# A change to a kernel

A Trainium2 kernel in Tile for eight cores. Each change is traced through the code before it is run; then its result is given, and at the end why.

## The inputs

From the reference program:

~~~python
kernel_name = 'mk_prb_d1_jaxref_r8_8d8976'
~~~

The reference program's inputs, by name, type and shape, before any split over the cores:

~~~text
L0_attn_x: bfloat16 [16, 256, 128]
L0_attn_Wq: bfloat16 [1024, 128]
L0_attn_Wk: bfloat16 [1024, 128]
L0_attn_Wv: bfloat16 [1024, 128]
L0_attn_Wa: bfloat16 [1024, 128]
L0_attn_ba: bfloat16 [1024]
L0_attn_Wb: bfloat16 [16, 128]
L0_attn_bb: bfloat16 [16]
L0_attn_Wg: bfloat16 [16, 128]
L0_attn_bg: bfloat16 [16]
L0_attn_WaR: bfloat16 [1024, 128]
L0_attn_baR: bfloat16 [1024]
L0_attn_Wo: bfloat16 [128, 1024]
L0_attn_ln_w: bfloat16 [128]
L0_attn_ln_b: bfloat16 [128]
L0_ffn_w1_w: bfloat16 [512, 128]
L0_ffn_w1_s: bfloat16 [512]
L0_ffn_w2_w: bfloat16 [512, 128]
L0_ffn_w2_s: bfloat16 [512]
L0_ffn_h1_w: bfloat16 [512, 512]
L0_ffn_h1_s: bfloat16 [512]
L0_ffn_h2_w: bfloat16 [512, 512]
L0_ffn_h2_s: bfloat16 [512]
L0_ffn_w3_w: bfloat16 [128, 512]
L0_ffn_w3_s: bfloat16 [128]
~~~

## The kernel

This version passes the check below.

~~~python
import numpy as np
import ml_dtypes
from contextlib import ExitStack
from concourse import mybir
ACT = mybir.ActivationFunctionType
ALU = mybir.AluOpType
BF = mybir.dt.bfloat16
F32 = mybir.dt.float32
LA_MAX = 220.0
def input_shard_spec():
    return {"L0_attn_x": (("core_a", "core_b", "hbm"), None, None)}
def _consts():
    i = np.arange(128)
    blk = i // 32
    same = (blk[:, None] == blk[None, :])
    tri = same * ((i[:, None] <= i[None, :]).astype(np.float32) - (i[:, None] % 32 <= 15).astype(np.float32))
    mid = ((blk[:, None] == np.arange(4)[None, :]) & (i[:, None] % 32 <= 15)).astype(np.float32)
    mid = np.concatenate([mid, np.zeros((128, 4), np.float32)], 1)
    s = (i % 32)[:, None]
    t = np.arange(32)[None, :]
    d = -(s < t).astype(np.float32)
    p = (s < t).astype(np.float32)
    q = (s <= t).astype(np.float32)
    i32 = (s == t).astype(np.float32)
    seln = np.zeros((128, 8, 32), np.float32)
    selb = np.zeros((128, 8, 128), np.float32)
    for hp in range(8):
        for par in range(2):
            seln[64 * par:64 * par + 64, hp, 2 * hp + par] = 1.0
            for ty in range(3):
                selb[32 * ty + 2 * hp + par, hp, 64 * par:64 * par + 64] = (-0.5, -1.0, -1.0)[ty]
    par = (blk[:, None] % 2 == np.arange(2)[None, :]).astype(np.float32)
    parts = [("par", par), ("ident", np.eye(128, dtype=np.float32)), ("trin", -tri), ("tria", tri), ("mid", mid),
             ("m96", np.concatenate([d, p, q], 1)), ("m64", np.concatenate([d, q], 1)), ("i32", i32),
             ("seln", seln.reshape(128, -1)), ("selb", selb.reshape(128, -1))]
    off, o = {}, 0
    for n, a in parts:
        off[n] = (o, o + a.shape[1])
        o += a.shape[1]
    return np.concatenate([a for _, a in parts], 1), off
def kernel(tc, ins, outs):
    nc = tc.nc
    V, S, G, T = nc.vector, nc.scalar, nc.gpsimd, nc.tensor
    I = {k[3:]: v for k, v in ins.items()}
    out = outs[0]
    with ExitStack() as es:
        c1 = es.enter_context(tc.sbuf_pool(name="c1", bufs=1))
        w2 = es.enter_context(tc.sbuf_pool(name="w2", bufs=2))
        wc = es.enter_context(tc.sbuf_pool(name="wc", bufs=2))
        pg = es.enter_context(tc.psum_pool(name="pg", bufs=8))
        def ps(dt=F32):
            return pg.tile([128, 512 if dt == F32 else 1024], dt, name="ps", tag="ps")
        def mm(o, l, r, start=True, stop=True):
            return T.matmul(o, l, r, start=start, stop=stop, skip_group_check=True)
        def act(o, i, f, **kw):
            return S.activation(o, i, f, **kw)
        def cp(eng, o, i):
            if eng is S:
                S.copy(o, i)
            else:
                V.tensor_copy(out=o, in_=i)
        def tt(o, a, b, op, eng=V):
            eng.tensor_tensor(out=o, in0=a, in1=b, op=op)
        S.preload_act_table_set("natural_log_exp_and_others")
        xt = c1.tile([128, 4, 128], BF, name="xt")
        for hf in range(2):
            nc.sync.dma_start(out=xt[:, 2 * hf:2 * hf + 2, :], in_=I["attn_x"][:, hf * 128:(hf + 1) * 128, :].rearrange("b t d -> t b d"))
        carr, off = _consts()
        ct = nc.inline_tensor(carr.astype(ml_dtypes.bfloat16), name="kconsts")
        cst = c1.tile([128, carr.shape[1]], BF, name="cst")
        nsm = off["trin"][0]
        nc.sync.dma_start(out=cst[:, :nsm], in_=ct[:, :nsm])
        wn = {}
        wnA = w2.tile([128, 4, 8, 128], BF, name="wnA", tag="Ai", bufs=1)
        wnB = w2.tile([128, 2, 8, 128], BF, name="wnB", tag="AA", bufs=1)
        for i, n in enumerate(("Wk", "Wa", "WaR", "Wq")):
            wn[n] = wnA[:, i]
        for i, n in enumerate(("Wv", "Wo")):
            wn[n] = wnB[:, i]
        def wload(n, eng):
            eng.dma_start(out=wn[n], in_=I["attn_" + n][:, :].rearrange("(r p) d -> p r d", p=128))
        wload("Wk", nc.sync)
        wload("Wa", nc.sync)
        nc.sync.dma_start(out=cst[:, nsm:], in_=ct[:, nsm:])
        barow = c1.tile([128, 1024], BF, name="barow")
        ones = c1.tile([128, 2, 128], BF, name="ones")
        bgb = c1.tile([128, 1], BF, name="bgb")
        bgn = c1.tile([32, 128], BF, name="bgn")
        V.memset(bgb[:], 0.0)
        V.memset(ones[:], 0.0)
        V.memset(ones[0:1, 0, :], 1.0)
        V.memset(ones[32:33, 1, :], 1.0)
        V.memset(barow[:], 0.0)
        lnwb = c1.tile([128, 2], BF, name="lnwb")
        G.dma_start(out=lnwb[:, 0:1], in_=I["attn_ln_w"][:].rearrange("(p o) -> p o", o=1))
        G.dma_start(out=lnwb[:, 1:2], in_=I["attn_ln_b"][:].rearrange("(p o) -> p o", o=1))
        G.dma_start(out=barow[0:1, :], in_=I["attn_ba"][:].rearrange("(o p) -> o p", o=1))
        G.dma_start(out=bgb[32:48, :], in_=I["attn_bb"][:].rearrange("(p o) -> p o", o=1))
        G.dma_start(out=bgb[64:80, :], in_=I["attn_bg"][:].rearrange("(p o) -> p o", o=1))
        G.dma_start(out=bgn[0:16, :], in_=I["attn_Wb"][:, :])
        G.dma_start(out=bgn[16:32, :], in_=I["attn_Wg"][:, :])
        G.dma_start(out=barow[32:33, :], in_=I["attn_baR"][:].rearrange("(o p) -> o p", o=1))
        wload("WaR", G)
        wload("Wq", G)
        wload("Wv", G)
        G.dma_start(out=wn["Wo"], in_=I["attn_Wo"][:, :].rearrange("p (r d) -> p r d", r=8))
        def C(n):
            return cst[:, off[n][0]:off[n][1]]
        ident, trin, tria = C("ident"), C("trin"), C("tria")
        midm = C("mid")[:, 0:4]
        m96, m64, i32 = C("m96"), C("m64"), C("i32")
        seln = C("seln").rearrange("p (h m) -> p h m", h=8)
        def bc(m, n):
            return m.unsqueeze(1).to_broadcast([128, n, m.shape[1]])
        epst = c1.tile([128, 1], F32, name="epst")
        V.memset(epst[:], 1e-5)
        st = c1.tile([128, 4, 6], F32, name="st")
        mv = c1.tile([128, 4, 2], F32, name="mv")
        for k in range(4):
            V.bn_stats(out=st[:, k, :], in_=xt[:, k, :])
            V.bn_aggr(out=mv[:, k, :], in_=st[:, k, :])
        rs = c1.tile([128, 4, 4], F32, name="rs")
        act(rs[:, :, 0], mv[:, :, 1], ACT.Ln, bias=epst[:])
        act(rs[:, :, 0], rs[:, :, 0], ACT.Exp, scale=-0.5)
        tt(rs[:, :, 1], rs[:, :, 0], rs[:, :, 0], ALU.mult)
        tt(rs[:, :, 1], rs[:, :, 1], mv[:, :, 1], ALU.mult)
        act(rs[:, :, 2], rs[:, :, 1], ACT.Ln, bias=epst[:])
        act(rs[:, :, 2], rs[:, :, 2], ACT.Exp, scale=-0.5)
        tt(rs[:, :, 3], rs[:, :, 2], rs[:, :, 0], ALU.mult)
        xn2 = c1.tile([128, 4, 128], BF, name="xn2")
        for k in range(4):
            V.tensor_scalar(out=xn2[:, k, :], in0=xt[:, k, :], scalar1=mv[:, k, 0:1], scalar2=rs[:, k, 3:4], op0=ALU.subtract, op1=ALU.mult)
        lnf = c1.tile([128, 2], F32, name="lnf")
        V.tensor_copy(out=lnf[:], in_=lnwb[:])
        xn2T = c1.tile([128, 512], BF, name="xn2T")
        p_ = ps(BF)
        for k in range(4):
            T.transpose(p_[:, k * 128:(k + 1) * 128], xn2[:, k, :], ident)
        V.tensor_scalar(out=xn2T[:], in0=p_[:, 0:512], scalar1=lnf[:, 0:1], scalar2=lnf[:, 1:2], op0=ALU.mult, op1=ALU.add)
        Fh = c1.tile([96, 4, 256], BF, name="Fh")
        G.memset(Fh[:], 0.0)
        nbg = c1.tile([128, 1], F32, name="nbg")
        lnbias = c1.tile([128, 1], F32, name="lnbias")
        V.memset(lnbias[0:32, :], 0.0)
        V.memset(lnbias[32:64, :], 1.0)
        V.memset(lnbias[64:128, :], 1.0)
        bgT = c1.tile([128, 2, 32], BF, name="bgT")
        V.memset(bgT[:], 0.0)
        def trans(dst, blocks, eng):
            p_ = ps(BF)
            for i, bl in enumerate(blocks):
                T.transpose(p_[:, i * 128:(i + 1) * 128], bl, ident)
            cp(eng, dst, p_[:, 0:128 * len(blocks)])
        WT = {}
        def wtrans(n, eng):
            WT[n] = c1.tile([128, 1024], BF, name="T" + n)
            trans(WT[n][:], [wn[n][:, r, :] for r in range(8)], eng)
        wtrans("Wk", S)
        wtrans("Wa", V)
        par = c1.tile([128, 2], F32, name="par")
        V.tensor_copy(out=par[:], in_=C("par"))
        wtrans("WaR", S)
        p_ = ps(BF)
        T.transpose(p_[:, 0:32], bgn[:], ident[0:32, 0:32])
        V.tensor_copy(out=bgT[:, :, 0:16], in_=p_[:, 0:32].rearrange("p (t h) -> p t h", t=2))
        G.tensor_scalar(out=nbg[:], in0=bgb[:], scalar1=-1.0, scalar2=None, op0=ALU.mult)
        Vt, Us, Ur, Ss, Sr, oT = {}, {}, {}, {}, {}, {}
        fsc = c1.tile([128, 2, 8, 2, 8], F32, name="fsc")
        H = [dict(), dict()]
        def alloc(hf):
            d = H[hf]
            d["KPQ"] = w2.tile([128, 8, 8, 96], BF, name="KPQ", tag="KPQ")
            d["KQR"] = w2.tile([128, 8, 8, 64], BF, name="KQR", tag="KQR")
            d["KnT"] = [w2.tile([128, 8, 4, 64], BF, name=f"KnT{s}", tag=f"KnT{s}") for s in range(2)]
            d["Gpq"] = w2.tile([128, 32, 96], BF, name="Gpq", tag="Gpq")
            d["Gqr"] = w2.tile([128, 32, 64], BF, name="Gqr", tag="Gqr")
            d["MT"] = [w2.tile([128, 32, 64], BF, name=f"MT{s}", tag=f"MT{s}") for s in range(2)]
        def phaseA(hf):
            d = H[hf]
            alloc(hf)
            n0 = hf * 256
            xs = xn2T[:, n0:n0 + 256]
            kb = w2.tile([128, 8, 256], BF, name="kb", tag="kb", bufs=1)
            qb = w2.tile([128, 8, 256], BF, name="qb", tag="qb", bufs=1)
            sp = w2.tile([128, 2, 2, 1024], BF, name="sp", tag="sp", bufs=1)
            def proj(dst, W, eng):
                for h2 in range(4):
                    p_ = ps()
                    for j in range(2):
                        mm(p_[:, j * 256:(j + 1) * 256], WT[W][:, (2 * h2 + j) * 128:(2 * h2 + j + 1) * 128], xs)
                    cp(eng, dst[:, 2 * h2:2 * h2 + 2, :], p_[:].rearrange("p (j n) -> p j n", j=2))
                    yield
            def alpha(si, W):
                for b in range(2):
                    ea = sp[:, si, b, :]
                    for j in range(2):
                        p_ = ps()
                        mm(p_[:], ones[:, si, :], barow[:, j * 512:(j + 1) * 512], start=True, stop=False)
                        mm(p_[:], xn2T[:, n0 + b * 128:n0 + (b + 1) * 128], WT[W][:, j * 512:(j + 1) * 512], start=False, stop=True)
                        act(sp[:, si, b, j * 512:(j + 1) * 512], p_[:], ACT.Exp, scale=-1.0)
                        yield
                    V.tensor_scalar(out=ea, in0=ea, scalar1=LA_MAX, scalar2=None, op0=ALU.min)
                    act(ea, ea, ACT.Ln, bias=1.0)
            yield from proj(kb, "Wk", V)
            yield from alpha(0, "Wa")
            k2 = w2.tile([128, 8, 256], BF, name="k2", tag="tmp", bufs=1)
            tt(k2[:], kb[:], kb[:], ALU.mult)
            p_ = ps()
            mm(p_[32:64, 0:256], bgT[:, 0, :], xs)
            mm(p_[64:96, 0:256], bgT[:, 1, :], xs)
            for hp in range(8):
                mm(p_[0:32, 0:256], seln[:, hp, :], k2[:, hp, :], start=hp == 0, stop=hp == 7)
            E = w2.tile([96, 256], F32, name="E", tag="E", bufs=1)
            act(E[32:64, :], p_[32:64, 0:256], ACT.Exp, scale=-1.0, bias=nbg[32:64, :])
            act(E[64:96, :], p_[64:96, 0:256], ACT.Exp, scale=-1.0, bias=nbg[64:96, :])
            V.tensor_scalar(out=E[0:32, :], in0=p_[0:32, 0:256], scalar1=1e-24, scalar2=None, op0=ALU.max)
            V.tensor_scalar(out=E[:], in0=E[:], scalar1=1e30, scalar2=None, op0=ALU.min)
            F = w2.tile([96, 256], F32, name="F", tag="F", bufs=1)
            act(F[:], E[:], ACT.Ln, bias=lnbias[0:96, :])
            for ty in range(3):
                r3 = slice(32 * ty, 32 * ty + 32)
                V.tensor_copy(out=Fh[r3, ty, :], in_=F[r3, :])
            tt(Fh[0:32, 3, :], F[0:32, :], Fh[0:32, 0, :], ALU.subtract)
            yield
            if hf == 0:
                wtrans("Wq", V)
                wtrans("Wv", V)
                wtrans("Wo", S)
                yield
            yield from alpha(1, "WaR")
            rnb = w2.tile([128, 8, 256], BF, name="rnb", tag="tmp", bufs=1)
            def sb(hp):
                return C("selb")[0:96, hp * 128:(hp + 1) * 128]
            for h2 in range(4):
                p_ = ps()
                for j in range(2):
                    mm(p_[:, j * 256:(j + 1) * 256], sb(2 * h2 + j), Fh[:, 0, :], start=True, stop=False)
                    mm(p_[:, j * 256:(j + 1) * 256], sb(2 * h2 + j), Fh[:, 3, :], start=False, stop=True)
                act(rnb[:, 2 * h2:2 * h2 + 2, :], p_[:].rearrange("p (j n) -> p j n", j=2), ACT.Exp)
                yield
            kh = kb
            tt(kh[:], kb[:], rnb[:], ALU.mult)
            yield from proj(qb, "Wq", S)
            AA = w2.tile([128, 2, 8, 8, 34], BF, name="AA", tag="AA", bufs=1)
            Ai = w2.tile([128, 2, 2, 8, 128], BF, name="Ai", tag="Ai", bufs=1)
            d["Kn"] = Kn = [Ai[:, s] for s in range(2)]
            KPQ, KQR = d["KPQ"], d["KQR"]
            pm = ps()
            pmv = pm[:, 0:128].rearrange("p (s h j) -> p s h j", s=2, h=8)
            for si in range(2):
                for hp in range(8):
                    for b in range(2):
                        mm(pmv[:, si, hp, b * 4:(b + 1) * 4], sp[:, si, b, hp * 128:(hp + 1) * 128], midm)
            RN = w2.tile([128, 2, 8, 2, 4], F32, name="RN", tag="RN")
            d["RN"] = RN
            act(AA[:, :, :, :, 1], pmv, ACT.Exp)
            act(RN[:].rearrange("p s h b c -> p s h (b c)"), pmv, ACT.Exp, scale=-1.0)
            yield
            kx = [None, None]
            for g in range(2):
                hs = slice(4 * g, 4 * g + 4)
                for hp in range(4 * g, 4 * g + 4):
                    pd = ps()
                    pdv = pd[:].rearrange("p (s n) -> p s n", s=2)
                    for si in range(2):
                        for b in range(2):
                            mm(pdv[:, si, b * 128:(b + 1) * 128], sp[:, si, b, hp * 128:(hp + 1) * 128], trin)
                    act(AA[:, :, hp, :, 2:34], pdv.rearrange("p s (j t) -> p s j t", j=8), ACT.Exp)
                    yield
                    pn = ps()
                    pnv = pn[:].rearrange("p (s n) -> p s n", s=2)
                    for si in range(2):
                        mm(pnv[:, si, :], sb(hp), Fh[:, 1 + si, :], start=si == 0, stop=False)
                    for si in range(2):
                        for b in range(2):
                            mm(pnv[:, si, b * 128:(b + 1) * 128], sp[:, si, b, hp * 128:(hp + 1) * 128], tria, start=False, stop=True)
                    act(Ai[:, :, :, hp, :], pnv.rearrange("p s (b n) -> p s b n", b=2), ACT.Exp)
                    yield
                khv = kh[:, hs, :].rearrange("p h (j t) -> p h j t", j=8)
                qv = qb[:, hs, :].rearrange("p h (j t) -> p h j t", j=8)
                def av(si, o):
                    return AA[:, si, hs, :, o:o + 32]
                tt(KPQ[:, hs, :, 0:32], khv, av(0, 2), ALU.mult)
                for si in range(2):
                    for b in range(2):
                        tt(Kn[si][:, b, hs], kh[:, hs, b * 128:(b + 1) * 128], Kn[si][:, b, hs], ALU.mult)
                    if si == 0:
                        tt(KQR[:, hs, :, 0:32], khv, av(1, 2), ALU.mult)
                tt(KPQ[:, hs, :, 32:64], khv, av(0, 1), ALU.mult, G)
                tt(KPQ[:, hs, :, 64:96], qv, av(0, 2), ALU.mult, V if g or hf == 0 else G)
                tt(KQR[:, hs, :, 32:64], qv, av(1, 2), ALU.mult, V if g == 0 or hf == 0 else G)
                d["ready", g] = True
                yield
            fv = fsc[:, :, :, :, 4 * hf:4 * hf + 4]
            for si in range(2):
                A33 = AA[:, si].rearrange("p h (b c) x -> p h b c x", b=2)
                tt(fv[:, si, :, :, 0:3], A33[:, :, :, 0:3, 33], RN[:, si, :, :, 1:4], ALU.mult)
                if hf == 0:
                    V.tensor_copy(out=fsc[:, si, :, :, 3], in_=A33[:, :, :, 3, 33])
            Vn = w2.tile([128, 2, 2, 512], BF, name="Vn", tag="sp", bufs=1)
            wv = WT["Wv"][:].rearrange("k (h p i) -> k h p i", h=8, p=2)
            for b in range(2):
                for p in range(2):
                    p_ = ps()
                    mm(p_[:].rearrange("p (h i) -> p h i", h=8), xn2T[:, n0 + b * 128:n0 + b * 128 + 128], wv[:, :, p, :])
                    cp(V if p else S, Vn[:, b, p, :], p_[:])
                yield
            for cc in range(4):
                v_ = Vt[4 * hf + cc] = wc.tile([128, 512], BF, name="Vt", tag="Vt", bufs=5)
                for p in range(2):
                    for b in range(2):
                        y = 2 * b + p
                        nc.sync.dma_start(out=v_[32 * y:32 * y + 32, :], in_=Vn[32 * cc:32 * cc + 32, b, p, :])
            for si in range(2):
                kx = w2.tile([128, 2, 8, 128], BF, name="kx", tag="tmp", bufs=1)
                kt = d["KnT"][si]
                for b in range(2):
                    trans(kx[:, b].rearrange("p h n -> p (h n)"), [Kn[si][:, b, hp, :] for hp in range(8)], S)
                    for cc in range(4):
                        for p in range(2):
                            y = 2 * b + p
                            nc.sync.dma_start(out=kt[32 * y:32 * y + 32, :, cc, :], in_=kx[32 * cc:32 * cc + 32, b, :, 64 * p:64 * p + 64])
                    yield
        YP = [(2 * b + p, p, b) for p in range(2) for b in range(2)]
        def inv(hf, si, g):
            d = H[hf]
            us = range(16 * g, 16 * g + 16)
            gs = slice(16 * g, 16 * g + 16)
            kn = d["Kn"][si]
            rhs = (d["KPQ"], d["KQR"])[si]
            tg = f"{si}{g}"
            gt, n, mask = ((d["Gpq"], 96, m96), (d["Gqr"], 64, m64))[si]
            G_ = gt[:, gs, :]
            per = 4 if si == 0 else 8
            PB = wc.tile([128, 16, 64], BF, name="PB", tag="PB" + tg, bufs=1)
            PM = wc.tile([128, 16, 64], BF, name="PM", tag="PM" + tg, bufs=1)
            for u0 in range(0, 16, per):
                p_ = ps()
                pv = p_[:, 0:per * n].rearrange("p (u n) -> p u n", n=n)
                for u in range(u0, u0 + per):
                    hp, cc = 4 * g + u // 4, u % 4
                    for y, p, b in YP:
                        mm(pv[32 * y:32 * y + 32, u - u0, :], kn[64 * p:64 * p + 64, b, hp, cc * 32:cc * 32 + 32],
                           rhs[64 * p:64 * p + 64, hp, b * 4 + cc, 0:n])
                tt(G_[:, u0:u0 + per, :], pv, bc(mask, per), ALU.mult)
                yield
            def pair(dst, src):
                V.tensor_scalar(out=dst[:, :, 0:32], in0=src, scalar1=par[:, 0:1], scalar2=None, op0=ALU.mult)
                act(dst[:, :, 32:64], src, ACT.Copy, scale=par[:, 1:2])
            def ptile():
                return wc.tile([128, 16, 32], BF, name="P", tag="P", bufs=2)
            def transp(src):
                P = ptile()
                V.transpose(out=P[:], in_=src)
                for i in range(2):
                    V.tensor_scalar(out=PB[:, :, 32 * i:32 * i + 32], in0=P[:], scalar1=par[:, i:i + 1], scalar2=None, op0=ALU.mult)
            PT0 = G_[:, :, 0:32]
            fl = "p u n -> p (u n)"
            transp(PT0)
            tt(PM[:, :, 32:64], PT0, bc(i32, 16), ALU.add)
            yield
            def addm(o, m):
                for b in range(2):
                    q = slice(64 * b, 64 * b + 64)
                    mm(o[q], ident[q, 64 * b:64 * b + 64], m[q], start=False)
            def sq(rhs_, n, u0=0, nu=16):
                pv = ps()[:, 0:nu * n].rearrange("p (u n) -> p u n", n=n)
                for u in range(u0, u0 + nu):
                    for b in range(2):
                        q = slice(64 * b, 64 * b + 64)
                        mm(pv[q, u - u0, :], PB[q, u, :], rhs_[q, u, :], start=u == u0, stop=False)
                return pv
            pv = sq(PT0, 32)
            cp(S, PM[:, :, 0:32], pv)
            transp(PM[:, :, 0:32])
            yield
            for k in range(3):
                for u0 in (0, 8):
                    us_ = slice(u0, u0 + 8)
                    pv = sq(PM, 64, u0, 8)
                    addm(pv[:, :, 32:64], PM[:, us_, 32:64])
                    cp(S, PM[:, us_, :], pv)
                transp(PM[:, :, 0:32])
                yield
            pv = sq(PM[:, :, 32:64], 32)
            addm(pv, PM[:, :, 32:64])
            pair(d["MT"][si][:, gs, :], pv)
            yield
        rr = {}
        def link(c, si):
            hf, cc = c // 4, c % 4
            d = H[hf]
            K = (d["KPQ"], d["KQR"])[si]
            Sh = (Ss, Sr)[si]
            Uh = (Us, Ur)[si]
            if c == 4:
                for b in range(2):
                    sv = Sh[4][b][:].rearrange("p (h i) -> p h i", h=8)
                    tt(sv, sv, d["RN"][:, si, :, b, 0].unsqueeze(2).to_broadcast([128, 8, 64]), ALU.mult)
            src = Vt[c][:] if si == 0 else rr[c][:]
            if c > 0:
                px = ps()
                for hp in range(8):
                    for y, p, b in YP:
                        mm(px[32 * y:32 * y + 32, hp * 64:(hp + 1) * 64], K[64 * p:64 * p + 64, hp, b * 4 + cc, 0:32],
                           Sh[c][b][64 * p:64 * p + 64, hp * 64:(hp + 1) * 64])
                rhs = wc.tile([128, 512], BF, name="rhs", tag=f"rhs{si}", bufs=1)
                tt(rhs[:], src, px[:], ALU.subtract)
                rh = rhs[:]
                yield
            else:
                rh = src
            pu = ps()
            U = Uh[c] = wc.tile([128, 512], BF, name=f"U{si}", tag=f"U{si}", bufs=2)
            for hp in range(8):
                for b in range(2):
                    q = slice(64 * b, 64 * b + 64)
                    mm(pu[q, hp * 64:(hp + 1) * 64], d["MT"][si][q, hp * 4 + cc, :], rh[q, hp * 64:(hp + 1) * 64])
            S.copy(U[:], pu[:])
            yield
            if c < 7:
                Sh[c + 1] = [wc.tile([128, 512], BF, name=f"S{si}{b}", tag=f"S{si}{b}", bufs=3 - si) for b in range(2)]
                for b in range(2):
                    pst = ps()
                    if c > 0:
                        mm(pst[:], ident, Sh[c][b][:], start=True, stop=False)
                    for hp in range(8):
                        for p in range(2):
                            q = slice(32 * (2 * b + p), 32 * (2 * b + p) + 32)
                            mm(pst[64 * p:64 * p + 64, hp * 64:(hp + 1) * 64],
                               d["KnT"][si][q, hp, cc, :], U[q, hp * 64:(hp + 1) * 64], start=(c == 0), stop=True)
                    tt(Sh[c + 1][b][:].rearrange("p (h i) -> p h i", h=8), pst[:].rearrange("p (h i) -> p h i", h=8),
                       fsc[:, si, :, b, c].unsqueeze(2).to_broadcast([128, 8, 64]), ALU.mult)
                yield
            if si == 0:
                pp = ps()
                if c > 0:
                    for hp in range(8):
                        for y, p, b in YP:
                            mm(pp[32 * y:32 * y + 32, hp * 64:(hp + 1) * 64], K[64 * p:64 * p + 64, hp, b * 4 + cc, 32:64],
                               Sh[c][b][64 * p:64 * p + 64, hp * 64:(hp + 1) * 64], start=hp == 0, stop=False)
                for hp in range(8):
                    for y, p, b in YP:
                        q = slice(32 * y, 32 * y + 32)
                        mm(pp[q, hp * 64:(hp + 1) * 64], d["Gpq"][q, hp * 4 + cc, 32:64], U[q, hp * 64:(hp + 1) * 64],
                           start=(c == 0), stop=True)
                r_ = rr[c] = wc.tile([128, 512], BF, name="rr", tag="rr", bufs=2)
                tt(r_[:], Vt[c][:], pp[:], ALU.subtract)
                V.tensor_scalar(out=r_[:], in0=r_[:], scalar1=1.0, scalar2=-1.0, op0=ALU.min, op1=ALU.max)
                yield
        def ochunk(c):
            hf, cc = c // 4, c % 4
            d = H[hf]
            for b in range(2):
                if cc == 0:
                    oT[hf, b] = wc.tile([128, 8, 128], BF, name="oT", tag=f"oT{b}", bufs=1)
                po = ps()
                pv = po[:, 0:256].rearrange("p (h n) -> p h n", h=8)
                if c > 0:
                    for hp in range(8):
                        for p in range(2):
                            q = slice(64 * p, 64 * p + 64)
                            mm(pv[q, hp, :], Ss[c][b][q, hp * 64:(hp + 1) * 64], d["KPQ"][q, hp, b * 4 + cc, 64:96], start=hp == 0, stop=False)
                            mm(pv[q, hp, :], Sr[c][b][q, hp * 64:(hp + 1) * 64], d["KQR"][q, hp, b * 4 + cc, 32:64], start=False, stop=False)
                for hp in range(8):
                    for p in range(2):
                        q = slice(64 * p, 64 * p + 64)
                        y = slice(32 * (2 * b + p), 32 * (2 * b + p) + 32)
                        mm(pv[q, hp, :], Us[c][y, hp * 64:(hp + 1) * 64], d["Gpq"][y, hp * 4 + cc, 64:96], start=(c == 0 and hp == 0), stop=False)
                        mm(pv[q, hp, :], Ur[c][y, hp * 64:(hp + 1) * 64], d["Gqr"][y, hp * 4 + cc, 32:64], start=False, stop=True)
                S.copy(oT[hf, b][:, :, cc * 32:(cc + 1) * 32], pv)
                yield
            if cc == 3:
                outproj(hf)
                yield
        res = c1.tile([128, 4, 128], F32, name="res")
        def ffn():
            fA = w2.tile([128, 2, 4, 512], BF, name="fA", tag="AA", bufs=1)
            fB = w2.tile([128, 3584], BF, name="fB", tag="sp", bufs=1)
            fn = {"h1": fA[:, 0], "h2": fA[:, 1], "w1": fB[:, 0:512].rearrange("p (r d) -> p r d", r=4),
                  "w2": fB[:, 512:1024].rearrange("p (r d) -> p r d", r=4)}
            nw3, w3s = fB[:, 2048:2560], fB[:, 2560:3072]
            fsb = c1.tile([128, 17], BF, name="fsb")
            for i, n in enumerate(("w1", "w2", "h1", "h2")):
                nc.sync.dma_start(out=fsb[:, 4 * i:4 * i + 4], in_=I["ffn_%s_s" % n][:].rearrange("(o p) -> p o", p=128))
            nc.sync.dma_start(out=fsb[:, 16:17], in_=I["ffn_w3_s"][:].rearrange("(p o) -> p o", o=1))
            for n in ("w1", "w2", "h1", "h2"):
                nc.sync.dma_start(out=fn[n], in_=I["ffn_%s_w" % n][:, :].rearrange("(r p) d -> p r d", p=128))
            nc.sync.dma_start(out=nw3, in_=I["ffn_w3_w"][:, :])
            ft = w2.tile([128, 4, 512], BF, name="ft", tag="KnT0")
            xn = ft[:, 0].rearrange("p (k d) -> p k d", k=4)
            xnf = w2.tile([128, 4, 128], F32, name="xnf", tag="tmp", bufs=1)
            for k in range(4):
                G.tensor_scalar(out=xnf[:, k, :], in0=xt[:, k, :], scalar1=mv[:, k, 0:1], scalar2=rs[:, k, 0:1], op0=ALU.subtract, op1=ALU.mult)
            G.tensor_copy(out=xn, in_=xnf[:])
            tt(res[:], xnf[:], xt[:], ALU.add, G)
            yield
            fs = c1.tile([128, 17], F32, name="fs")
            V.tensor_copy(out=fs[:], in_=fsb[:])
            xnT = ft[:, 1]
            trans(xnT, [xn[:, k, :] for k in range(4)], V)
            yield
            w1T = ft[:, 2]
            w2T = ft[:, 3]
            trans(w1T, [fn["w1"][:, r, :] for r in range(4)], V)
            yield
            trans(w2T, [fn["w2"][:, r, :] for r in range(4)], S)
            yield
            hT = {}
            hTt = w2.tile([128, 2, 4, 512], BF, name="hTt", tag="Ai", bufs=1)
            for i, n in enumerate(("h1", "h2")):
                hT[n] = hTt[:, i]
                for ib in range(0, 4, 2):
                    p_ = ps(BF)
                    for j in range(2):
                        for ob in range(4):
                            T.transpose(p_[:, j * 512 + ob * 128:j * 512 + (ob + 1) * 128], fn[n][:, ob, (ib + j) * 128:(ib + j + 1) * 128], ident)
                    cp(V if ib else S, hT[n][:, ib:ib + 2, :], p_[:].rearrange("p (j n) -> p j n", j=2))
                    yield
            V.tensor_scalar(out=w3s, in0=nw3, scalar1=fs[:, 16:17], scalar2=None, op0=ALU.mult)
            w3T = fB[:, 3072:3584].rearrange("p (a b) -> p a b", a=4)
            trans(fB[:, 3072:3584], [w3s[:, i * 128:(i + 1) * 128] for i in range(4)], V)
            yield
            s1 = w2.tile([128, 4, 512], BF, name="s1", tag="kb", bufs=1)
            for ob in range(4):
                pa = ps()
                mm(pa[:], w1T[:, ob * 128:(ob + 1) * 128], xnT)
                act(s1[:, ob, :], pa[:], ACT.Silu, scale=fs[:, ob:ob + 1])
                pb = ps()
                mm(pb[:], w2T[:, ob * 128:(ob + 1) * 128], xnT)
                V.scalar_tensor_tensor(out=s1[:, ob, :], in0=pb[:], scalar=fs[:, 4 + ob:5 + ob], in1=s1[:, ob, :], op0=ALU.mult, op1=ALU.mult)
                yield
            cur = s1
            for li, n in enumerate(("h1", "h2")):
                nx = w2.tile([128, 4, 512], BF, name="g" + n, tag=("qb", "tmp")[li], bufs=1)
                for ob in range(4):
                    pa = ps()
                    for ib in range(4):
                        mm(pa[:], hT[n][:, ib, ob * 128:(ob + 1) * 128], cur[:, ib, :], start=ib == 0, stop=ib == 3)
                    act(nx[:, ob, :], pa[:], ACT.Gelu, scale=fs[:, 8 + 4 * li + ob:9 + 4 * li + ob])
                    yield
                cur = nx
            pf = ps()
            for k in range(4):
                for ib in range(4):
                    mm(pf[:, k * 128:(k + 1) * 128], cur[:, ib, k * 128:(k + 1) * 128], w3T[:, ib, :], start=ib == 0, stop=ib == 3)
            tt(res[:], res[:], pf[:].rearrange("p (k d) -> p k d", k=4), ALU.add)
            yield
        att = {}
        def outproj(hf):
            WoT = WT["Wo"][:].rearrange("p (h d) -> p h d", h=8)
            pf = ps()
            for b in range(2):
                for hp in range(8):
                    mm(pf[:, b * 128:(b + 1) * 128], oT[hf, b][:, hp, :], WoT[:, hp, :], start=hp == 0, stop=hp == 7)
            if hf == 0:
                att[hf] = c1.tile([128, 256], F32, name="att")[:]
                S.copy(att[hf], pf[:, 0:256])
            else:
                att[hf] = pf[:, 0:256]
        def outphase(hf):
            mine = c1.tile([128, 2, 128], BF, name=f"mine{hf}")
            tt(mine[:], att[hf].rearrange("p (b d) -> p b d", b=2), res[:, 2 * hf:2 * hf + 2, :], ALU.add)
            every = w2.tile([128, 8, 256], BF, name=f"every{hf}", tag=("kb", "qb")[hf], bufs=1)
            with tc.collective(replica_groups=[list(range(8))], shared_outs=[every[:]], sems=1) as cc:
                (recv,) = cc.sems
                cc.remote_dma_broadcast_einops(every[:], mine[:].rearrange("p b d -> p (b d)"), remote_sem=recv, repeat="R p f -> S p R f")
                cc.wait_inc(recv, 16, acquire=[every[:]])
            nc.sync.dma_start(out=out[:, hf * 128:(hf + 1) * 128, :].rearrange("r t d -> t r d"),
                              in_=every[:].rearrange("p r (b d) -> p (r b) d", b=2))
        def rrobin(*gens):
            gens = list(gens)
            while gens:
                for g_ in list(gens):
                    try:
                        next(g_)
                    except StopIteration:
                        gens.remove(g_)
        def until(gen, cond):
            for _ in gen:
                if cond():
                    return
        def lockstep(*gens):
            gens = list(gens)
            while gens:
                for g_ in list(gens):
                    try:
                        next(g_)
                    except StopIteration:
                        gens.remove(g_)
                yield
        def links(lo, hi, rtail):
            for c in range(lo, hi):
                gl = [link(c, 0)]
                if c > 0:
                    gl.append(link(c - 1, 1))
                yield from lockstep(*gl)
                if c > 0:
                    yield from ochunk(c - 1)
            if rtail:
                yield from link(hi - 1, 1)
                yield from ochunk(hi - 1)
        def mix(*pairs):
            live = [[g_, w_, 0.0] for g_, w_ in pairs]
            while live:
                for e in list(live):
                    e[2] += e[1]
                    while e[2] >= 1:
                        e[2] -= 1
                        try:
                            next(e[0])
                        except StopIteration:
                            live.remove(e)
                            break
                yield
        def run(gen):
            for _ in gen:
                pass
        def seq(*gens):
            for g_ in gens:
                yield from g_
        a0 = phaseA(0)
        until(a0, lambda: H[0].get(("ready", 0)))
        i00, i10 = inv(0, 0, 0), inv(0, 1, 0)
        until(mix((a0, 1), (i00, 0.4), (i10, 0.4)), lambda: H[0].get(("ready", 1)))
        a1 = phaseA(1)
        inv0 = lockstep(i00, i10, inv(0, 0, 1), inv(0, 1, 1))
        until(mix((inv0, 1), (a0, 1)), lambda: a0.gi_frame is None)
        alive = lambda g_: g_.gi_frame is not None
        m = mix((inv0, 1), (a1, 2))
        until(m, lambda: not alive(inv0))
        def a1gen():
            for _ in a1:
                yield
                if H[1].get(("ready", 1)):
                    break
            yield from lockstep(a1, inv(1, 0, 0), inv(1, 1, 0), inv(1, 0, 1), inv(1, 1, 1))
        run(mix((links(0, 4, False), 1), (a1gen(), 1)))
        run(mix((links(4, 8, True), 1), (ffn(), 1)))
        outphase(0)
        outphase(1)
~~~

## The check

Each version is built for the chip and then run in the instruction-level simulator with its race detector on. The run must end, and the outputs must be finite and agree with the reference within bounds. A version can fail by a data race, a semaphore race, a deadlock, NaN or inf, wrong values, a read of memory that it has not written, or a refusal by the build. The simulator fills memory that was never written with NaN and refuses most reads of bytes that still belong to an earlier tile. Tile gives a tile its slot at its first write; tiles of one tag take their slots in the order in which the code first writes them, while other ready work may be reordered; a deadlock over slots is found when the kernel is built. The race detector takes semaphore waits and drains, with what follows from them, as order. Queue order serves between TensorE's matmuls and transposes, except in the row-tile case below; on another engine it does not order a compute instruction's write after an earlier compute instruction's read, whatever the distance. It also counts as data races, when nothing orders them, two engines on one PSUM bank and 32-partition quadrant, reads included; two matmuls from different row tiles of one tiling mode into one bank and quadrant; and two Pool instructions in which different Q7 cores both read or both write the same 16 partitions, the cores being counted from each operand's start partition. A wait on an engine's compute instruction covers its earlier compute instructions. Most reads of SBUF or PSUM bytes last written under another tensor's name are refused, padding included.

## Change 1, to the kernel above

~~~diff
--- before.py
+++ after.py
@@ -28,7 +28,7 @@
         for par in range(2):
             seln[64 * par:64 * par + 64, hp, 2 * hp + par] = 1.0
             for ty in range(3):
-                selb[32 * ty + 2 * hp + par, hp, 64 * par:64 * par + 64] = (-0.5, -1.0, -1.0)[ty]
+                selb[32 * ty + 2 * hp + par, hp, 64 * par:64 * par + 64] = -0.5
     par = (blk[:, None] % 2 == np.arange(2)[None, :]).astype(np.float32)
     parts = [("par", par), ("ident", np.eye(128, dtype=np.float32)), ("trin", -tri), ("tria", tri), ("mid", mid),
              ("m96", np.concatenate([d, p, q], 1)), ("m64", np.concatenate([d, q], 1)), ("i32", i32),
@@ -137,7 +137,7 @@
         for k in range(4):
             T.transpose(p_[:, k * 128:(k + 1) * 128], xn2[:, k, :], ident)
         V.tensor_scalar(out=xn2T[:], in0=p_[:, 0:512], scalar1=lnf[:, 0:1], scalar2=lnf[:, 1:2], op0=ALU.mult, op1=ALU.add)
-        Fh = c1.tile([96, 4, 256], BF, name="Fh")
+        Fh = c1.tile([96, 3, 256], BF, name="Fh")
         G.memset(Fh[:], 0.0)
         nbg = c1.tile([128, 1], F32, name="nbg")
         lnbias = c1.tile([128, 1], F32, name="lnbias")
@@ -178,6 +178,9 @@
         def phaseA(hf):
             d = H[hf]
             alloc(hf)
+            if hf == 1:
+                wtrans("Wo", S)
+                yield
             n0 = hf * 256
             xs = xn2T[:, n0:n0 + 256]
             kb = w2.tile([128, 8, 256], BF, name="kb", tag="kb", bufs=1)
@@ -203,29 +206,29 @@
                     act(ea, ea, ACT.Ln, bias=1.0)
             yield from proj(kb, "Wk", V)
             yield from alpha(0, "Wa")
-            k2 = w2.tile([128, 8, 256], BF, name="k2", tag="tmp", bufs=1)
-            tt(k2[:], kb[:], kb[:], ALU.mult)
-            p_ = ps()
-            mm(p_[32:64, 0:256], bgT[:, 0, :], xs)
-            mm(p_[64:96, 0:256], bgT[:, 1, :], xs)
-            for hp in range(8):
-                mm(p_[0:32, 0:256], seln[:, hp, :], k2[:, hp, :], start=hp == 0, stop=hp == 7)
-            E = w2.tile([96, 256], F32, name="E", tag="E", bufs=1)
-            act(E[32:64, :], p_[32:64, 0:256], ACT.Exp, scale=-1.0, bias=nbg[32:64, :])
-            act(E[64:96, :], p_[64:96, 0:256], ACT.Exp, scale=-1.0, bias=nbg[64:96, :])
-            V.tensor_scalar(out=E[0:32, :], in0=p_[0:32, 0:256], scalar1=1e-24, scalar2=None, op0=ALU.max)
-            V.tensor_scalar(out=E[:], in0=E[:], scalar1=1e30, scalar2=None, op0=ALU.min)
-            F = w2.tile([96, 256], F32, name="F", tag="F", bufs=1)
-            act(F[:], E[:], ACT.Ln, bias=lnbias[0:96, :])
-            for ty in range(3):
-                r3 = slice(32 * ty, 32 * ty + 32)
-                V.tensor_copy(out=Fh[r3, ty, :], in_=F[r3, :])
-            tt(Fh[0:32, 3, :], F[0:32, :], Fh[0:32, 0, :], ALU.subtract)
+            with tc.high_priority():
+                k2 = w2.tile([128, 8, 256], BF, name="k2", tag="tmp", bufs=1)
+                tt(k2[:], kb[:], kb[:], ALU.mult)
+                p_ = ps()
+                mm(p_[32:64, 0:256], bgT[:, 0, :], xs)
+                mm(p_[64:96, 0:256], bgT[:, 1, :], xs)
+                for hp in range(8):
+                    mm(p_[0:32, 0:256], seln[:, hp, :], k2[:, hp, :], start=hp == 0, stop=hp == 7)
+                E = w2.tile([96, 256], F32, name="E", tag="E", bufs=1)
+                act(E[32:64, :], p_[32:64, 0:256], ACT.Exp, scale=-1.0, bias=nbg[32:64, :])
+                act(E[64:96, :], p_[64:96, 0:256], ACT.Exp, scale=-1.0, bias=nbg[64:96, :])
+                V.tensor_scalar(out=E[0:32, :], in0=p_[0:32, 0:256], scalar1=1e-24, scalar2=None, op0=ALU.max)
+                V.tensor_scalar(out=E[:], in0=E[:], scalar1=1e30, scalar2=None, op0=ALU.min)
+                F = w2.tile([96, 256], F32, name="F", tag="F", bufs=1)
+                act(F[:], E[:], ACT.Ln, bias=lnbias[0:96, :])
+                for ty in range(3):
+                    r3 = slice(32 * ty, 32 * ty + 32)
+                    V.tensor_scalar(out=Fh[r3, ty, :], in0=F[r3, :], scalar1=1.0 + (ty > 0), scalar2=None, op0=ALU.mult)
+                tt(Fh[32:64, 0, :], F[0:32, :], Fh[0:32, 0, :], ALU.subtract)
             yield
             if hf == 0:
                 wtrans("Wq", V)
                 wtrans("Wv", V)
-                wtrans("Wo", S)
                 yield
             yield from alpha(1, "WaR")
             rnb = w2.tile([128, 8, 256], BF, name="rnb", tag="tmp", bufs=1)
@@ -234,8 +237,7 @@
             for h2 in range(4):
                 p_ = ps()
                 for j in range(2):
-                    mm(p_[:, j * 256:(j + 1) * 256], sb(2 * h2 + j), Fh[:, 0, :], start=True, stop=False)
-                    mm(p_[:, j * 256:(j + 1) * 256], sb(2 * h2 + j), Fh[:, 3, :], start=False, stop=True)
+                    mm(p_[:, j * 256:(j + 1) * 256], sb(2 * h2 + j), Fh[:, 0, :])
                 act(rnb[:, 2 * h2:2 * h2 + 2, :], p_[:].rearrange("p (j n) -> p j n", j=2), ACT.Exp)
                 yield
             kh = kb
~~~

### Trace

1. The hunks in order.
 - `_consts`: the three `selb` weights become -0.5 for all of `ty` 0, 1, 2. Shape is unchanged.
 - `Fh` shrinks from [96, 4, 256] to [96, 3, 256], so slot 3 goes.
 - `phaseA`: `wtrans("Wo", S)` plus a `yield` is added at the top for `hf == 1`. It touches `wnB` (tag "AA"), `WT["Wo"]` and one "ps" bank.
 - The k2/E/F block is wrapped in `tc.high_priority()`. The copies into `Fh` become scaled copies, and the residual moves to `Fh[32:64, 0, :]`.
 - In the `hf == 0` branch, `wtrans("Wo", S)` is removed.
 - The `rnb` matmuls lose the accumulating `Fh[:, 3, :]` matmul, and one matmul per `j` remains.

2. Arithmetic of `selb` and `Fh`. Does -0.5 everywhere still give the old exponents? For `ty = 0` the scale is `1.0 + (ty > 0)` = 1.0, and for 1 and 2 it is 2.0. Slot 1 holds 2F in rows 32:64 and zeros elsewhere, so -0.5 × 2F = -F. Slot 2 does the same in rows 64:96. Doubling before rounding to bf16 is exact, so the rounding is as before.

 Slot 0 now holds the high part in rows 0:32 and F − high in rows 32:64. Column hp of `selb` has -0.5 at row 2hp+par and at row 32+2hp+par. For hp = 0, rows 0, 1 meet rows 32, 33; for hp = 3, rows 6, 7 meet 38, 39; for hp = 7, rows 14, 15 meet 46, 47. The sum is -0.5(high + low), the old value. Rows 64:96 of slot 0 keep the zeros of `G.memset(Fh[:], 0.0)`. Rows 16:32 are ln(1e-24), finite, and meet zero weights; rows 48:64 are likewise finite against zeros. The values agree.

3. Legality of `tt(Fh[32:64, 0, :], F[0:32, :], Fh[0:32, 0, :], ALU.subtract)`. Both SBUF inputs start at partition 0, so this is not the two-quadrant input case that the Trainium skill (VectorE: DVE Perf Modes) warns about. The output starts at 32, with 32 partitions. That page's model treats input and output start quadrants as separate quantities. The read of `Fh[0:32, 0, :]` follows the `ty = 0` write, and Tile tracks the dependency. No remaining line names slot 3: the `pnv` matmuls use `1 + si`, thus 1 and 2.

4. The `rnb` matmuls. Each `j` now has one matmul with default `start=True, stop=True`. For `j = 1` the start clears the written bits of the whole bank, but the data of columns 0:256 stays and receives no further accumulation. The finished half is safe, and the Exp activation reads both halves afterwards. This closes.

5. The high-priority block. It contains tag "tmp" (`k2`), one "ps" tile, E and F. Priority alters the choice among ready work, not the dependencies, and no `yield` lies inside the `with`. Nothing fails here.

6. The move of `Wo`. Who owns the bytes of `wn["Wo"]`? The setup has `wnB = w2.tile([128, 2, 8, 128], BF, name="wnB", tag="AA", bufs=1)`, with `wn["Wv"] = wnB[:, 0]` and `wn["Wo"] = wnB[:, 1]`. The tag has a single slot. `phaseA(0)` itself declares `AA = w2.tile([128, 2, 8, 8, 34], BF, name="AA", tag="AA", bufs=1)`, first written by `act(AA[:, :, :, :, 1], pmv, ACT.Exp)`.

 Before the change, the readers of `wnB` were `wtrans("Wv", V)` and `wtrans("Wo", S)`, both in the `hf == 0` branch above that first write. Now the Wo transposes are at the top of `phaseA(1)`.

7. When does `phaseA(1)` begin? `a1 = phaseA(1)` only creates the generator. It is first advanced in `m = mix((inv0, 1), (a1, 2))`, after `until(mix((inv0, 1), (a0, 1)), lambda: a0.gi_frame is None)`. So all of `phaseA(0)` is traced before the Wo transposes. The release of `wnB` depends on all its accessors, now including those late transposes. The first write to AA of half 0 therefore waits for them.

8. Can the scheduler lift the Wo transposes ahead of AA? Their inputs are ready early: `wnB[:, 1]` comes from a DMA at setup, `ident` from `cst`, and `WT["Wo"]` has a slot of its own in `c1`. The suspicion closes only if their PSUM tile can be had early. `trans` takes `p_ = ps(BF)`, tag "ps", 8 slots, and tiles of one tag are first written in code order. The Wo tile thus stands behind every earlier "ps" tile of `phaseA(0)` and behind the `inv` tiles traced before `a1`.

9. The "ps" line from AA on, walked by hand.
 - `pm` is written by the `midm` matmuls. Its readers are the AA write and the RN write; the AA write cannot run, so `pm` keeps slot 1.
 - hp = 0: `pd` is written, and its reader `act(AA[:, :, hp, :, 2:34], ...)` cannot run. It keeps slot 2.
 - hp = 0: `pn` is read into `Ai`, tag "Ai". The old owner `wnA` (Wk, Wa, WaR, Wq) has all its transposes traced in setup and in the `hf == 0` branch, so it frees and `pn` is released.
 - hp = 1, 2, 3: three more `pd` tiles stay, making five held.
 - Next in code come `inv(0, 0, 0)`, `inv(0, 1, 0)` and group g = 1. The first `inv` tile is written by matmuls that read `rhs` = KPQ columns, made by `tt(KPQ[:, hs, :, 0:32], khv, av(0, 2), ALU.mult)`, an AA read. That matmul cannot start, so this tile never gets its first write, and no later "ps" tile may be first written before it.

 Even on the count alone, `pm` plus eight `pd` tiles make nine, above eight slots.

10. The cycle is closed: AA needs the slot of `wnB`; `wnB` is held for the Wo transposes; these need a "ps" tile behind the `inv` tiles; those need KPQ; KPQ needs AA. Every edge comes from code order or a data dependency, so no choice among ready work escapes it. The high-priority block precedes it and changes no edge.

11. Weighing. The numerics of the folded residual hold, and the new partition-32 output has a single quadrant of inputs. The misplaced reader of `wnB` makes a slot cycle on every schedule, and it is met at the build, before any data moves. The forecast is a deadlock over the "AA" slot and the "ps" order.

Verdict before the run: it deadlocks (chance of passing: 3 in 100).

### Result

The version deadlocked.

~~~text
concourse.bass_interp.DeadlockException: Deadlock detected!
Tile AA_370 (needed by I-406, InstActivation from kernel.py::56) is waiting for a slot of tag 'AA' (without tag= or offset=, a tile's tag is its name) of pool 'w2' (bufs=1); all of that tag's slots are held by wnB_113.
If the tiles on a line above must be live at the same time, raise bufs= for their tag or give some of them another tag.
Core 0, ins I-407, InstActivation from kernel.py::56 deadlocked waiting for instruction I-406, InstActivation from kernel.py::56 to start in instruction I-407
Core 0, ins I-464, InstTensorTensor from kernel.py::63 deadlocked waiting for instruction I-455, InstActivation from kernel.py::56 to complete in instruction I-464
Core 0, ins I-464, InstTensorTensor from kernel.py::63 deadlocked waiting for instruction I-441, InstActivation from kernel.py::56 to complete in instruction I-464
Core 0, ins I-470, InstTensorTensor from kernel.py::63 deadlocked waiting for i
~~~

## Trying a fix

Step 10 found this fault: the message's `AA_370`, needed by I-406, waits in pool `w2` for the single "AA" slot held by `wnB_113`, whose Wo readers now come too late. The repair tried here keeps raw Wo outside tag "AA"; tag "res" is unused until `ffn`.

~~~diff
--- before.py
+++ after.py
@@ -73,9 +73,10 @@
         wn = {}
         wnA = w2.tile([128, 4, 8, 128], BF, name="wnA", tag="Ai", bufs=1)
-        wnB = w2.tile([128, 2, 8, 128], BF, name="wnB", tag="AA", bufs=1)
+        wnB = w2.tile([128, 8, 128], BF, name="wnB", tag="AA", bufs=1)
+        wnC = c1.tile([128, 8, 128], BF, name="wnC", tag="res")
         for i, n in enumerate(("Wk", "Wa", "WaR", "Wq")):
             wn[n] = wnA[:, i]
-        for i, n in enumerate(("Wv", "Wo")):
-            wn[n] = wnB[:, i]
+        wn["Wv"] = wnB[:]
+        wn["Wo"] = wnC[:]
         def wload(n, eng):
             eng.dma_start(out=wn[n], in_=I["attn_" + n][:, :].rearrange("(r p) d -> p r d", p=128))
~~~

`wnB` now ends with the Wv transposes, traced before the first AA write, so the cycle opens. `wnC` takes 2048 bytes per partition, exactly the size of `res`, so the space total does not grow. The new wait, of the first `res` write in `ffn` for the late Wo transposes, points backward in code order. The extra `yield` only delays half 1. What remains is a fault hidden behind the deadlock, perhaps in the high-priority block or the partition-32 output, which seems unlikely. Chance of passing: 88 in 100.

The patched version passed the check.

The run confirms that with Wo out of tag "AA" the build finishes and the values agree; the patched version was not run on a chip. The patch cures the fault and keeps the late transposes. It gives up a little freedom: the first `res` write in `ffn` now waits for the Wo transposes and the load before them. Keeping raw Wo out of tag "AA" is not the only repair: moving the Wo transposes back to the `hf == 0` branch would also open the cycle, but would undo that hunk. By the code, the two-slot tag "Gqr" would be another place for raw Wo; neither was run. No run tested the high-priority block or the residual hunk alone.

## Why change 1 failed

Deciding rule, from the stated check: a tile gets its slot at its first write, in code order per tag, and that write waits until the slot's earlier tile has had its last access. Before the change, both `wtrans("Wv", V)` and `wtrans("Wo", S)` stood in the `hf == 0` branch, ahead of AA's first write, so every reader of `wnB` came before the tile that needed its slot.

On a chip. The build stops while the instructions are being ordered, so no program exists and nothing reaches a chip.

The trace in hindsight. Steps 6 to 10 decided it, and they hold. Recounted for step 9, `pm` plus `pd` for hp = 0, 1, 2, 3 is five, and `pm` plus eight `pd` tiles is nine; the second figure is a separate bound, since the `inv` tile already blocks the line. Step 9 puts the `inv` tiles directly after these five, which is not the code order: `mix((a0, 1), (i00, 0.4), (i10, 0.4))` advances `a0` three times before `i00` first runs, so the `pd` tiles of hp = 4 and 5 come before the first `inv` tile. Seven slots are then held, still below eight, and the line stops at the same `inv` tile. The failing run shows that the transposes, which stand outside the high-priority block, were not lifted past AA. The printed message shows the AA slot and its holder; the "ps" part of the cycle rests on the code. The patched version leaves the transposes where the change put them and passes, so their late place was harmful only while raw Wo shared the "AA" slot.

To carry over. When a change moves a read of a tile later, find the tile that takes over its slot: the next of its tag with one slot, as here. Check whether that tile is first written before the read in code order, and whether the read itself waits on that tile, through its data or through another slot, here a PSUM one.
